# A change to a kernel

A Trainium2 kernel in raw Bass. Each change is traced through the code before it is run; then its result is given, and at the end why.

## The inputs

From the reference program:

~~~python
kernel_name = 'mk_adj_ffn_d1_adj_r2_f91e2a'
~~~

The reference program's inputs, by name, type and shape:

~~~text
x: float32 [64, 128, 384]
adj: float32 [64, 128, 128]
L0_gnn_Wq: float32 [384, 384]
L0_gnn_Wk: float32 [384, 384]
L0_gnn_Wv: float32 [384, 384]
L0_gnn_bv: float32 [384]
L0_gnn_Wo: float32 [384, 384]
L0_gnn_bo: float32 [384]
L0_ffn_router_w: float32 [4, 384]
L0_ffn_router_b: float32 [4]
L0_ffn_w1: float32 [4, 384, 768]
L0_ffn_b1: float32 [4, 768]
L0_ffn_w2: float32 [4, 768, 384]
L0_ffn_b2: float32 [4, 384]
L0_ffn_ln_g: float32 [384]
L0_ffn_ln_b: float32 [384]
~~~

## The kernel

This version passes the check below. Parts that the changes do not touch are left out, as marked.

~~~python
import math
from contextlib import ExitStack
import concourse.bass as bass
from concourse import mybir
F32 = mybir.dt.float32
F32R = mybir.dt.float32r
I32 = mybir.dt.int32
ALU = mybir.AluOpType
ACT = mybir.ActivationFunctionType
AX = mybir.AxisListType
P = 128
BANK = 512
# ... lines 13 to 18 left out
def reached(engine, semaphore, count):
    if not isinstance(count, int) or count > 0:
        engine.wait_ge(semaphore, count)
def gnn_moe_kernel(nc, x, adj, Wq, Wk, Wv, bv, Wo, bo, router_w, router_b, w1, b1, w2, b2, ln_g, ln_b, out):
    B, N, D = x.shape
    E, _, F = w1.shape
    HEAD = 32
    HEADS = D // HEAD
# ... lines 27 to 32 left out
    PTC = HEADS * N // BANK
    HPB = BANK // N
    HALF = F // 2
# ... lines 36 to 45 left out
    with ExitStack() as ctx:
        def sb(name, shape, dt=F32, to=ctx):
            return to.enter_context(nc.sbuf_tensor(name, shape, dt))
# ... lines 49 to 58 left out
        pooled = sb("pooled", [P, B, DC])
        gate = sb("gate", [P, B, K, 2])
        expert = sb("expert", [P, B, K], I32)
        st_z = sb("st_z", [P, 6])
        mv_z = sb("mv_z", [P, 2])
        rs_z = sb("rs_z", [P, 1])
        gate_col = sb("gate_col", [P, 4, 2])
        w1_lo = sb("w1_lo", [P, E, DC, F], F32R)
# ... lines 67 to 79 stand in the diff
        v_sb = [[sb(f"v_sb{p}{g}", [P, D], F32, s1) for g in range(2)] for p in range(2)]
        bv_wide = sb("bv_wide", [P, D], F32, s1)
        bo_wide = sb("bo_wide", [P, D], F32, s1)
        unused = sb("unused", [P, 256], F32, s1)
        q_t = [sb("q_t0", [P, DC, 2 * N], F32, s1)]
        k_t = [sb("k_t0", [P, DC, 2 * N], F32, s1)]
        wt_hi.append(sb("wt_hi2", [P, DC, D], F32R, s1))
# ... lines 87 to 101 left out
        pt = [sb(f"pt{c}", [P, BANK], F32, s1) for c in range(PTC)]
# ... lines 103 to 112 left out
        xu = [sb(f"xu{p}", [P, 2, 2, D], F32, s1) for p in range(2)] + xu
# ... lines 114 to 139 left out
        b1_wide = sb("b1_wide", [P, E, 2, HALF])
# ... lines 141 to 157 left out
        for name, tiles in (("unused", (unused,)), ("qk0", (q_t[0], k_t[0])), ("wv", (wt_hi[2], wt_lo[2])), ("xt1", (xt_hi[1], xt_lo[1])), ("adj", adj_in),
                            ("qk1", (q_t[1], k_t[1])), ("att0", (att[0],)), ("prob0", (prob[0],)), ("att1", (att[1],)), ("fold", (fold,)),
                            ("prob1", (prob[1],)), ("pt", pt), ("inv_t", (inv_t,)), ("inv_sum", inv_sum), ("ot0", (ot[0], ot_hi[0], ot_lo[0]))):
# ... lines 161 to 164 left out
        bank = [ps(f"bank{i}", [P, BANK]) for i in range(8)]
# ... lines 166 to 172 left out
        xu_stored = [[sem(f"xu_stored{p}{g}") for g in range(2)] for p in range(3)]
        ut_stored = [sem(f"ut_stored{g}") for g in range(2)]
        st1_done, mv1_ready = sem("st1_done"), sem("mv1_ready")
        rs1_eps, rs1_root, rs1_ready, xn_done = sem("rs1_eps"), sem("rs1_root"), sem("rs1_ready"), sem("xn_done")
# ... lines 177 to 182 left out
        pt_mm, pt_act, pt_vec = sem("pt_mm"), sem("pt_act"), sem("pt_vec")
        in_mm, inv_taken = sem("in_mm"), sem("inv_taken")
        o_mm, ot_done, ot_hi_done, ot_lo_done = sem("o_mm"), sem("ot_done"), sem("ot_hi_done"), sem("ot_lo_done")
        wo_mm, xbo_done, x1_done = sem("wo_mm"), sem("xbo_done"), sem("x1_done")
# ... lines 187 to 190 left out
        weighed_done, logit_mm, logits_taken, route_step, gap_done, tanh_gap, routed = sem("weighed_done"), sem("logit_mm"), sem("logits_taken"), sem("route_step"), sem("gap_done"), sem("tanh_gap"), sem("routed")
# ... lines 192 to 196 left out
        b1_loaded, b2_loaded, ln_loaded = sem("b1_loaded"), sem("b2_loaded"), sem("ln_loaded")
# ... lines 198 to 211 left out
        STEPS = range(-6, B + 4)
        def has(n):
            return 0 <= n < B
# ... lines 215 to 222 left out
        def stored(p):
            return (PAIRS - p + 2) // 3
        def qk_count(h):
            return 2 * (min(h, B - 3) + 3)
        def expert_steps(engine, step):
            for b in range(4):
                step(b, b % 4, b // 4)
            engine.wait_ge(routed, 2)
# ... lines 231 to 235 left out
        def every_expert_step(engine, step):
            for b in range(B + 2):
                if b == 4:
                    engine.wait_ge(routed, 2)
# ... lines 240 to 255 left out
        hid_ps, at_ps, y_ps = (bank[0:2], (bank[7], bank[6])), bank[2:4], bank[4:6]
        logit_ps = [bank[i][:, D:D + E * ROUTED] for i in (7, 5)]
        def last_job(b, k):
            return isinstance(b, int) and (b, k) == (B - 1, K - 1)
        def act_tiles(b, k):
            if last_job(b, k):
                return tuple(ut_in[i][:].rearrange("p s c n -> p (s c) n") for i in range(2)) + (hid_ps[0],)
            if isinstance(b, int) and (b, k) == (0, 0):
                return at_hi, at_lo, (bank[2], bank[5])
            return at_hi, at_lo, at_ps
        @block.sync
        def _(sp):
            def load_x(t):
                sp.dma_start(x_in[t % 2][:], x[2 * t:2 * t + 2].rearrange("g n d -> n g d")).then_inc(x_loaded[t % 2], 16)
            def load_residual(t):
                sp.dma_start(xu[t % 3][:, :, 0, :], x[2 * t:2 * t + 2].rearrange("g n d -> n g d")).then_inc(xu_loaded[t % 3], 16)
# ... lines 272 to 281 left out
            sp.dma_start(bv_wide[:], bv.rearrange("(o d) -> o d", o=1).partition_broadcast(P)).then_inc(bv_loaded, 16)
# ... lines 283 to 286 left out
            sp.dma_start(bo_wide[:], bo.rearrange("(o d) -> o d", o=1).partition_broadcast(P)).then_inc(small_loaded, 16)
            sp.dma_start(rb_wide[:], router_b.rearrange("(o d) -> o d", o=1).partition_broadcast(P)).then_inc(small_loaded, 16)
# ... lines 289 to 311 left out
            for h in STEPS:
                t = h // 2
                if h % 2 == 1 and 2 <= t + 4 < PAIRS:
                    reached(sp, xn_done, 2 * (t + 2) + 2)
                    load_x(t + 4)
                if h % 2 == 1 and 2 <= t + 1 < PAIRS:
                    for g in range(2):
                        reached(sp, xu_stored[(t + 1) % 3][g], 16 * ((t + 1) // 3))
# ... lines 320 to 330 left out
                if h == B - 1:
                    sp.wait_ge(o_mm, B - 2)
# ... lines 333 to 335 left out
                if has(n):
                    reached(sp, u_done, n + 1)
                    sp.dma_start(xu_dram[n], xu[third(n)][:, n % 2]).then_inc(xu_stored[third(n)][n % 2], 16)
# ... lines 339 to 343 left out
            for g in range(2):
                for p in range(3):
                    sp.wait_ge(xu_stored[p][g], 16 * stored(p))
# ... lines 347 to 353 left out
            sp.wait_ge(wo_mm, B)
# ... lines 355 to 365 left out
            def load_rest():
                sp.wait_ge(logit_mm, 2)
                load_xz(2, 2)
                sp.dma_start(lng_wide[:], ln_g.rearrange("(o d) -> o d", o=1).partition_broadcast(P)).then_inc(ln_loaded, 16)
                sp.dma_start(lnb_wide[:], ln_b.rearrange("(o d) -> o d", o=1).partition_broadcast(P)).then_inc(ln_loaded, 16)
            def expert_step(b, m, lap):
                if isinstance(b, int) and b == 3:
                    sp.wait_ge(routed, 2)
                    load_xz(3, 3)
                finish(b, m)
                if isinstance(b, int) and b == 0:
                    store_ut(B - 1)
                    sp.wait_ge(ut_stored[1], 16 * (B // 2))
                    sp.dma_start(b2_wide[:].rearrange("p e d -> p (e d)"), b2.rearrange("(o e) d -> o (e d)", o=1).partition_broadcast(P)).then_inc(b2_loaded, 16)
# ... lines 380 to 388 left out
        def _(pe):
# ... lines 390 to 395 left out
            def transpose_weights(m):
                pe.wait_ge(w_loaded[m], 16)
                for dc in range(DC):
# ... lines 399 to 401 left out
                    for oc in range(DC):
                        last = nc.tensor.transpose(bank[n % 4][:, oc * P:(oc + 1) * P],
                                                   w_raw[m][:, oc, dc * P:(dc + 1) * P], ident[:])
                    last.then_inc(wt_mm, 1)
            def scores(n):
# ... lines 407 to 409 left out
                reached(pe, pt_act, 2 * (n - 1))
                reached(pe, pt_vec, n - 1)
                reached(pe, pooled_done, n - 3)
                for c in range(DC):
                    for r in range(QUAD):
                        rows = slice(HEAD * r, HEAD * (r + 1))
                        last = nc.tensor.matmul(bank[r][:, c * N:(c + 1) * N], q_t[p][rows, c, cols], k_t[p][rows, c, cols],
                                                start=True, stop=True)
                last.then_inc(s_mm, 1)
            def project_qk(h):
# ... lines 420 to 426 left out
                for oc in range(DC):
                    acc = bank[4 + oc // 2][:, (oc % 2) * 2 * N:(oc % 2 + 1) * 2 * N]
# ... lines 429 to 432 left out
            def project_v(n):
                p, cols = slot(n), slice((n % 2) * N, (n % 2 + 1) * N)
                if n == 0:
                    pe.wait_ge(wt_lo_done, 3 * DC)
                if n == B - 8:
                    pe.wait_ge(logits_taken, 1)
                reached(pe, xt_lo_done, n + 1)
                reached(pe, v_done, n)
                split_product(bank[7][:, 0:D], [(xt_hi[p][:, c, cols], xt_lo[p][:, c, cols]) for c in range(DC)],
                              [(wt_hi[2][:, c, :], wt_lo[2][:, c, :]) for c in range(DC)]).then_inc(v_mm, 1)
# ... lines 443 to 448 stand in the diff
            def transpose_probs(n, c):
                reached(pe, exp_done, HEADS * n + HPB * (c + 1))
                reached(pe, max_done, QUAD * min(n + 2, B))
                if c < 2:
                    reached(pe, pt_act, 2 * (n - 1) + c + 1)
                else:
                    reached(pe, pt_vec, n)
                for i in range(HPB):
                    last = nc.tensor.transpose(bank[c][:, i * N:(i + 1) * N], prob[n % 2][:, c * HPB + i, :], ident[:])
                last.then_inc(pt_mm, 1)
            def spread_inverse(n):
                reached(pe, inv_done, n + 1)
                reached(pe, qk_done, qk_count(n + 1))
                reached(pe, inv_taken, n)
                for c in range(DC):
                    last = nc.tensor.transpose(bank[5][:, c * N:(c + 1) * N], inv_sum[n % 2][:, QUAD * c:QUAD * (c + 1)].rearrange("p h d -> p (h d)"), ident[:])
                last.then_inc(in_mm, 1)
            def attend(n):
                p, g = slot(n), n % 2
                reached(pe, pt_act, 2 * n + 2)
                reached(pe, pt_vec, n + 1)
# ... lines 470 to 472 left out
                for c in range(DC):
                    for r in range(QUAD):
                        hh, head = r * DC + c, QUAD * c + r
                        last = nc.tensor.matmul(bank[4][HEAD * r:HEAD * (r + 1), c * N:(c + 1) * N], v_sb[p][g][:, head * HEAD:(head + 1) * HEAD],
                                                pt[hh // HPB][:, (hh % HPB) * N:(hh % HPB + 1) * N], start=True, stop=True)
                last.then_inc(o_mm, 1)
            def transpose_u(n):
                reached(pe, u_done, n + 1)
                reached(pe, max_done, QUAD * min(n + 4, B))
                reached(pe, pooled_done, n)
                for c in range(DC):
                    last = nc.tensor.transpose(bank[3][:, c * N:(c + 1) * N], xu[third(n)][:, n % 2, 1, c * P:(c + 1) * P], ident[:])
                last.then_inc(ut_mm, 1)
            def transpose_x(n):
                reached(pe, xn_done, n + 1)
                reached(pe, xt_lo_done, n)
                reached(pe, x1_done, n - 6)
                for c in range(DC):
                    last = nc.tensor.transpose(bank[6][:, c * N:(c + 1) * N], xn[n % 2][:, c * P:(c + 1) * P], ident[:])
                last.then_inc(xt_mm, 1)
            def logits(half):
                pe.wait_ge(weighed_done, (half + 1) * DC)
                pe.wait_ge(const_ready, 1)
                reached(pe, logits_taken, half)
                for c in range(DC):
                    last = nc.tensor.matmul(logit_ps[half], ones[:], weighed[:, c].rearrange("p e b -> p (e b)"),
                                            start=c == 0, stop=c == DC - 1)
                last.then_inc(logit_mm, 1)
            def choice(b, k):
                i = b * K + k
                cell = expert[0:1].rearrange("p b k -> p (b k)")
                cell = cell[:, i:i + 1] if isinstance(i, int) else cell[:, bass.ds(i, 1)]
                return pe.value_load(cell, min_val=0, max_val=E - 1)
            def first_layer(b, k, m, lap, e):
                i = b * K + k
                reached(pe, ut_split, b + 1)
                for s in range(2):
                    reached(pe, hid_done, 2 * i + s - 3)
                    if isinstance(i, int) and i == 1:
                        pe.wait_ge((v_done, x1_done)[s], B)
# ... lines 513 to 518 left out
            for h in STEPS:
                if h == 0:
                    pe.wait_ge(wt_lo_done, 4 * DC)
                if has(h):
                    scores(h)
                if has_qk(h):
                    project_qk(h)
                if h == B + 1:
                    pe.wait_ge(routed, 1)
                    pe.wait_ge(w1h_loaded, 16 * E)
# ... lines 529 to 560 stand in the diff
                if h == -2:
                    transpose_weights(3)
            def transpose_act(b, k):
                i = b * K + k
                _, _, banks = act_tiles(b, k)
                if last_job(b, k):
                    pe.wait_ge(hid_done, 2 * i)
                else:
                    reached(pe, at_lo_done, 2 * i)
                for c in range(FC):
                    if c % DC == 0:
                        reached(pe, a_ready[k], 2 * b + c // DC + 1)
                        if isinstance(i, int) and i == 0:
                            pe.wait_ge((pt_vec, inv_taken)[c // DC], B)
# ... lines 575 to 594 left out
            def expert_step(b, m, lap):
                for k in range(K):
                    ahead = isinstance(b, int) and b == 0
                    first_e = choice(b, k) if graph(b, 0) and not ahead else None
                    if graph(b, -1):
                        second_e = choice(b - 1, k)
# ... lines 601 to 612 left out
                    if isinstance(b, int) and (b, k) == (1, 0):
                        logits(1)
            every_expert_step(pe, expert_step)
        @block.scalar
        def _(act):
            def round_weights(m):
                for n in range(m * DC, (m + 1) * DC):
                    act.wait_ge(wt_mm, n + 1)
                    nc.scalar.activation(wt_hi[m][:, n % DC, :], bank[n % 4][:, 0:D], ACT.Copy).then_inc(wt_hi_done, 1)
            def round_o(n):
                g = n % 2
                reached(act, ot_done, n + 1)
                reached(act, wo_mm, n - 1)
                reached(act, ot_lo_done, n - 1)
                nc.scalar.activation(flat(ot_hi[g][:]), flat(ot[g][:]), ACT.Copy).then_inc(ot_hi_done, 1)
            def round_x(n):
                p, cols = slot(n), slice((n % 2) * N, (n % 2 + 1) * N)
                reached(act, xt_mm, n + 1)
                nc.scalar.activation(xt_hi[p][:, :, cols], bank[6][:, 0:D].rearrange("p (c n) -> p c n", c=DC), ACT.Copy).then_inc(xt_hi_done, 1)
            def exps(n, quadrants):
                g = n % 2
                for r in quadrants:
                    reached(act, max_done, QUAD * n + r + 1)
                    if r == 0:
                        reached(act, pt_mm, PTC * (n - 1))
                        reached(act, guard_done, n - 1)
                    for c in range(DC):
                        hh, head = r * DC + c, QUAD * c + r
                        nc.scalar.activation(prob[g][:, hh, :], att[g][:, head, :], ACT.Exp, bias=neg_max[g][:, head:head + 1], scale=-1.0,
                                             accum_out=row_sum[g][:, head:head + 1]).then_inc(exp_done, 1)
            def normalise_x1(n):
                p, g = third(n), n % 2
                reached(act, rs2_ready, n + 1)
                reached(act, ut_mm, n - 3)
                nc.scalar.activation(xu[p][:, g, 1, :], xu[p][:, g, 0, :], ACT.Identity, bias=shift2[g][:], scale=rs2[g][:]).then_inc(u_done, 1)
            def take_qk(h):
# ... lines 649 to 651 left out
                nc.scalar.activation(to[:, 0:2, :], bank[4][:].rearrange("p (c n) -> p c n", c=2), ACT.Copy, scale=scale).then_inc(qk_done, 1)
                reached(act, qk_mm, 2 * (h + 2) + 2)
                nc.scalar.activation(to[:, 2, :], bank[5][:, 0:2 * N], ACT.Copy, scale=scale).then_inc(qk_done, 1)
            def take_probs(n, c):
                reached(act, pt_mm, PTC * n + c + 1)
                nc.scalar.activation(pt[c][:], bank[c][:], ACT.Copy).then_inc(pt_act, 1)
            def take_u(n):
                g = n % 2
                reached(act, ut_mm, n + 1)
                reached(act, ut_stored[g], 16 * (n // 2))
                nc.scalar.activation(flat(ut_out[g][:]), bank[3][:, 0:D], ACT.Copy).then_inc(ut_taken, 1)
            def take_inverse(n):
                reached(act, in_mm, n + 1)
                reached(act, ot_done, n)
                nc.scalar.activation(flat(inv_t[:]), bank[5][:, 0:D], ACT.Copy).then_inc(inv_taken, 1)
            def normalise_x(n):
# ... lines 668 to 670 left out
                nc.scalar.activation(xn[g][:], x_in[slot(n)][:, g, :], ACT.Identity, bias=shift1[g][:], scale=rs1[g][:]).then_inc(xn_done, 1)
# ... lines 672 to 679 left out
            def load_w1_hi(e):
                act.dma_start(w1_hi[:, e].bitcast(F32), w1h_dram[e]).then_inc(w1h_loaded, 16)
            def load_w2(first, last):
                cols = slice(under[first][0], under[last][1])
                act.dma_start(w2_both[:].rearrange("p h e c d -> p (h e c d)")[:, cols].bitcast(F32),
                              w2_dram.rearrange("p h e c d -> p (h e c d)")[:, cols]).then_inc(w2_loaded, 16)
            def load_under_projections(h):
                if h == FIRST + 2 * PIECES + 3:
                    for p in range(3):
# ... lines 689 to 700 stand in the diff
                    act.wait_ge(s_mm, B - 2)
                    load_w2("unused", "qk0")
            def load_under_values():
                act.wait_ge(v_mm, B)
                load_w2("wv", "xt1")
            def load_under_residuals():
# ... lines 707 to 713 stand in the diff
                act.wait_ge(exp_done, HEADS * (B - 1))
                act.wait_ge(fold_done, FOLDS * (B - 1))
                act.wait_ge(pt_mm, PTC * (B - 1))
                load_w2("adj", "prob0")
            def load_under_exps():
                act.wait_ge(exp_done, HEADS * B)
                act.wait_ge(fold_done, FOLDS * B)
                load_w2("att1", "fold")
            def load_under_probs():
                act.wait_ge(pt_mm, PTC * B)
                load_w2("prob1", "prob1")
            def load_under_attended():
                act.wait_ge(ot_done, B)
                act.wait_ge(wo_mm, B - 1)
                load_w2("pt", "ot0")
            def round_ut(b, m, lap):
                reached(act, ut_loaded[m % 2], 16 * (2 * lap + m // 2 + 1))
                nc.scalar.activation(flat(ut_in[m % 2][:, 0]), flat(ut_in[m % 2][:, 1]).bitcast(F32), ACT.Copy).then_inc(ut_rounded, 1)
# ... lines 732 to 734 left out
            def choice(b, k):
                i = b * K + k
                cell = expert[0:1].rearrange("p b k -> p (b k)")
                cell = cell[:, i:i + 1] if isinstance(i, int) else cell[:, bass.ds(i, 1)]
                return act.value_load(cell, min_val=0, max_val=E - 1)
            def activate(b, k, e):
# ... lines 741 to 747 left out
                with act.Else():
# ... lines 749 to 753 left out
                        nc.scalar.activation(half_t[:], half_t[:], ACT.Square, scale=-0.5, bias=half_col[:]).then_inc(square_done, 1)
                        act.wait_ge(square_done, i + 1)
                        nc.scalar.activation(inverse[:], half_t[:], ACT.Square, scale=SEED_G ** 0.5, bias=seed_in[:]).then_inc(seed_half, 1)
                    with act.Else():
                        for s in range(2):
                            reached(act, hid_done, 2 * i + s + 1)
                            nc.scalar.activation(hid[k][:, s], hid[k][:, s], ACT.Gelu).then_inc(a_ready[k], 1)
# ... lines 761 to 775 stand in the diff
                    round_weights(1)
                if piece(h) is not None:
                    round_piece(piece(h))
                if h == B - 4:
# ... lines 780 to 794 stand in the diff
                    load_under_projections(h)
# ... lines 796 to 818 stand in the diff
                    round_weights(0)
                if h == -3:
# ... lines 821 to 830 stand in the diff
                reached(act, gate_copied, i + 1)
                col = (m * K + k) % 4
                hi, _, banks = act_tiles(b, k)
                for s in range(2):
                    nc.scalar.activation(flat(hi[:, s * DC:(s + 1) * DC, :]), banks[s][:, 0:HALF],
                                         ACT.Copy, scale=gate_col[:, col, 1:2]).then_inc(at_hi_done, 1)
            def invert(b, k, e):
# ... lines 838 to 846 left out
            def expert_step(b, m, lap):
                for k in range(K):
                    if graph(b, 0):
                        e = choice(b, k)
                        if not isinstance(b, int) or (b, k) != (0, 0):
                            activate(b, k, e)
# ... lines 853 to 856 left out
                    if isinstance(b, int) and (b, k) == (0, 1):
                        take_u(B - 1)
# ... lines 859 to 862 left out
                    if k == 0 and graph(b, 1) and not (isinstance(b, int) and b < 1):
                        round_ut(b + 1, (m + 1) % 4, lap + (m + 1) // 4)
            expert_steps(act, expert_step)
        @block.gpsimd
        def _(pool):
# ... lines 868 to 882 left out
            def rest_of_o(n):
                g = n % 2
                reached(pool, ot_hi_done, n + 1)
                reached(pool, wo_mm, n - 1)
                nc.gpsimd.tensor_tensor(flat(ot_lo[g][:]), flat(ot[g][:]), flat(ot_hi[g][:]).bitcast(F32), ALU.subtract).then_inc(ot_lo_done, 1)
            def root1(n):
                g = n % 2
                reached(pool, mv1_ready, n + 1)
                reached(pool, xn_done, n - 1)
# ... lines 892 to 896 left out
            def root2(n):
                g = n % 2
                reached(pool, mv2_ready, n + 1)
                reached(pool, u_done, n - 1)
                nc.gpsimd.tensor_scalar(rs2[g][:], mv2[g][:, 1:2], EPS, None, ALU.add).then_inc(rs2_eps, 1)
                pool.wait_ge(rs2_eps, n + 1)
                nc.gpsimd.tensor_tensor(rs2[g][:], rs2[g][:], neg_half[:], ALU.pow).then_inc(rs2_root, 1)
                pool.wait_ge(rs2_root, n + 1)
                nc.gpsimd.tensor_scalar(shift2[g][:], mv2[g][:, 0:1], rs2[g][:], -1.0, ALU.mult, ALU.mult).then_inc(rs2_ready, 1)
# ... lines 906 to 917 left out
            def guard_sums(n):
                reached(pool, folded_done, n + 1)
                nc.gpsimd.tensor_scalar(pad[:], folded[:], 0.0, HUGE, ALU.is_equal, ALU.mult).then_inc(pad_done, 1)
                reached(pool, exp_done, HEADS * (n + 1))
                reached(pool, inv12_done, n)
                pool.wait_ge(pad_done, n + 1)
                nc.gpsimd.tensor_tensor(guarded[:], pad[:], row_sum[n % 2][:], ALU.add).then_inc(guard_done, 1)
            def add_output_bias(n):
# ... lines 926 to 932 stand in the diff
                    guard_sums(h - 1)
                if h == 2:
                    pool.wait_ge(small_loaded, 16 * (2 + DC))
                if has(h - 2):
                    add_output_bias(h - 2)
                if has(h - 3):
                    root2(h - 3)
                if has(h):
# ... lines 941 to 946 stand in the diff
                    reached_before(pool, mv_z_ready, b - 1)
                    nc.gpsimd.tensor_scalar(rs_z[:], mv_z[:, 1:2], EPS, None, ALU.add).then_inc(rs_z_eps, 1)
                    reached(pool, rs_z_eps, b - 1)
                    nc.gpsimd.tensor_tensor(rs_z[:], rs_z[:], neg_half[:], ALU.pow).then_inc(rs_z_ready, 1)
                if graph(b, -1):
                    if isinstance(b, int) and b == 1:
                        pool.wait_ge(ln_loaded, 32)
# ... lines 954 to 960 left out
        def _(dve):
            def rest_of_weights(m):
                for n in range(m * DC, (m + 1) * DC):
                    dve.wait_ge(wt_hi_done, n + 1)
                    nc.vector.tensor_tensor(wt_lo[m][:, n % DC, :], bank[n % 4][:, 0:D],
                                            wt_hi[m][:, n % DC, :].bitcast(F32), ALU.subtract).then_inc(wt_lo_done, 1)
            def add_bias_and_max(n, quadrants):
                p, g = slot(n), n % 2
                for r in quadrants:
# ... lines 970 to 975 left out
                    for c in range(DC):
                        head = QUAD * c + r
                        last = nc.vector.tensor_tensor_reduce(out=att[g][:, head, :], in0=bank[r][:, c * N:(c + 1) * N], in1=adj_in[p][:, g, :],
# ... lines 979 to 981 left out
            def rest_of_x(n):
                p, cols = slot(n), slice((n % 2) * N, (n % 2 + 1) * N)
                reached(dve, xt_hi_done, n + 1)
                nc.vector.tensor_tensor(xt_lo[p][:, :, cols], bank[6][:, 0:D].rearrange("p (c n) -> p c n", c=DC),
                                        xt_hi[p][:, :, cols].bitcast(F32), ALU.subtract).then_inc(xt_lo_done, 1)
            def greatest_part(n):
                reached(dve, fold_done, FOLDS * (n + 1))
                reached(dve, extreme_done, n + 1)
                reached(dve, pad_done, n)
                nc.vector.tensor_reduce(folded[:], part[:], AX.X, ALU.max).then_inc(folded_done, 1)
            def invert_sums(n):
                g = n % 2
                reached(dve, guard_done, n + 1)
                nc.vector.reciprocal(inverse_sum[:], guarded[:]).then_inc(inv12_done, 1)
                dve.wait_ge(inv12_done, n + 1)
                nc.vector.tensor_reduce(inv_sum[g][:], inverse_sum[:].rearrange("p (h o i) -> p h o i", o=1, i=1).to_broadcast([P, HEADS, HEAD, 1]),
                                        AX.X, ALU.max).then_inc(inv_done, 1)
            def residual(n):
                p, g = third(n), n % 2
                reached(dve, wo_mm, n + 1)
                reached(dve, xbo_done, n + 1)
                nc.vector.tensor_tensor(xu[p][:, g, 0, :], bank[6][:, 0:D], xu[p][:, g, 0, :], ALU.add).then_inc(x1_done, 1)
                dve.wait_ge(x1_done, n + 1)
                reached(dve, rs2_ready, n - 1)
# ... lines 1006 to 1015 stand in the diff
                reached(dve, rs1_ready, n - 1)
                nc.vector.bn_stats(st1[g][:], x_in[p][:, g, :]).then_inc(st1_done, 1)
                dve.wait_ge(st1_done, n + 1)
                nc.vector.bn_aggr(mv1[g][:], st1[g][:]).then_inc(mv1_ready, 1)
            def sum_nodes(n):
                reached(dve, ut_taken, n + 1)
                nc.vector.tensor_reduce(pooled[:, n, :], bank[3][:, 0:D].rearrange("p (c n) -> p c n", c=DC), AX.X, ALU.add).then_inc(pooled_done, 1)
            def divide(n):
                g = n % 2
                reached(dve, o_mm, n + 1)
                reached(dve, inv_taken, n + 1)
                reached(dve, ot_lo_done, n - 1)
                nc.vector.tensor_tensor(flat(ot[g][:]), bank[4][:, 0:D], flat(inv_t[:]), ALU.mult).then_inc(ot_done, 1)
                if n >= B - 3:
                    dve.wait_ge(ot_done, n + 1)
                    reached(dve, wo_mm, n - 1)
                    nc.vector.tensor_copy(flat(ot_hi[g][:]), flat(ot[g][:])).then_inc(ot_hi_done, 1)
                    dve.wait_ge(ot_hi_done, n + 1)
                    nc.vector.tensor_tensor(flat(ot_lo[g][:]), flat(ot[g][:]), flat(ot_hi[g][:]).bitcast(F32), ALU.subtract).then_inc(ot_lo_done, 1)
            def take_v(n):
# ... lines 1036 to 1038 left out
                nc.vector.tensor_tensor(v_sb[slot(n)][n % 2][:], bank[7][:, 0:D], bv_wide[:], ALU.add).then_inc(v_done, 1)
# ... lines 1040 to 1043 left out
            def rest_of_ut(b, m, lap):
                reached(dve, ut_rounded, b + 1)
                raw_half = flat(ut_in[m % 2][:, 1])
                nc.vector.tensor_tensor(raw_half, raw_half.bitcast(F32), flat(ut_in[m % 2][:, 0]).bitcast(F32), ALU.subtract).then_inc(ut_split, 1)
# ... lines 1048 to 1088 left out
            def route_gates(half):
# ... lines 1090 to 1093 left out
                nc.vector.tensor_tensor(gate[:, graphs, :, 1], gate[:, graphs, :, 0], factor[:, 0].rearrange("p k b -> p b k"), ALU.mult).then_inc(routed, 1)
            def choice(b, k):
                i = b * K + k
                cell = expert[0:1].rearrange("p b k -> p (b k)")
                cell = cell[:, i:i + 1] if isinstance(i, int) else cell[:, bass.ds(i, 1)]
                return dve.value_load(cell, min_val=0, max_val=E - 1)
            def take_hidden(b, k, m, lap, e):
                i = b * K + k
                col = (m * K + k) % 4
                g = gate[:].rearrange("p b k f -> p (b k f)")
                g = g[:, 2 * i:2 * i + 2] if isinstance(i, int) else g[:, bass.ds(i * 2, 2)]
                reached(dve, h_mm, i + 1)
                for s in range(2):
                    nc.vector.tensor_tensor(hid[k][:, s], hid_ps[k][s][:, 0:HALF],
                                            b1_wide[:].rearrange("p e s f -> p (e s f)")[:, bass.ds(e * F + s * HALF, HALF)],
                                            ALU.add).then_inc(hid_done, 1)
                nc.vector.tensor_copy(gate_col[:, col, :], g).then_inc(gate_copied, 1)
            def route_first_half(step):
# ... lines 1112 to 1115 left out
                if step == 2:
                    route_rest()
                if step == 3:
                    route_greatest(0, 1)
                if step == 4:
                    route_expert(0, 1)
                if step == 5:
# ... lines 1123 to 1129 stand in the diff
                    add_bias_and_max(h, (0, 1))
                if has(h + 4):
                    rest_of_x(h + 4)
                if h == -3:
                    rest_of_weights(1)
                    rest_of_weights(2)
                if has(h):
# ... lines 1137 to 1169 stand in the diff
                    weigh(0)
                if h == B - 11:
# ... lines 1172 to 1177 stand in the diff
                hi, lo, banks = act_tiles(b, k)
                for s in range(2):
                    reached(dve, at_hi_done, 2 * i + s + 1)
                    reached(dve, gate_copied, i + 1)
                    nc.vector.scalar_tensor_tensor(out=flat(lo[:, s * DC:(s + 1) * DC, :]), in0=banks[s][:, 0:HALF],
                                                   scalar=gate_col[:, col, 1:2], in1=flat(hi[:, s * DC:(s + 1) * DC, :]).bitcast(F32),
                                                   op0=ALU.mult, op1=ALU.subtract).then_inc(at_lo_done, 1)
            def add_output_bias(b, k, m, lap, e):
                i = b * K + k
                col = (m * K + k) % 4
                z = xz[m][:, 1, :]
                reached(dve, xz_loaded[m], 16 * (lap + 1))
                reached(dve, gate_copied, i + 1)
                reached(dve, bias_done, i)
                nc.vector.scalar_tensor_tensor(out=z, in0=b2_wide[:].rearrange("p e d -> p (e d)")[:, bass.ds(e * D, D)],
                                               scalar=gate_col[:, col, 0:1], in1=z, op0=ALU.mult, op1=ALU.add).then_inc(bias_done, 1)
# ... lines 1194 to 1256 left out
            def expert_step(b, m, lap):
                experts = []
                for k in range(K):
                    if graph(b, 0):
                        experts.append(choice(b, k))
                        if not isinstance(b, int) or b > 0:
                            take_hidden(b, k, m, lap, experts[k])
                    if k == 0 and graph(b, -2):
                        add_experts(b - 2, (m - 2) % 4)
                    if isinstance(b, int) and (b, k) in ((1, 1), (2, 0)):
                        if b == 1:
                            dve.wait_ge(b2_loaded, 16)
                        for late in range(K):
                            add_output_bias(b - 1, late, b - 1, 0, choice(b - 1, late))
                    if k == 1:
                        for late in range(K):
                            if graph(b, 0) and (not isinstance(b, int) or b > 1):
                                add_output_bias(b, late, m, lap, experts[late])
# ... lines 1275 to 1282 left out
                    if isinstance(b, int) and (b, k) == (0, 1):
                        sum_nodes(B - 1)
# ... lines 1285 to 1287 left out
                    if k == 0 and graph(b, 1) and not (isinstance(b, int) and b < 1):
                        rest_of_ut(b + 1, (m + 1) % 4, lap + (m + 1) // 4)
# ... lines 1290 to 1308 left out
~~~

## The check

Each version is built for the chip and then run in the instruction-level simulator with its race detector on. The run must end, and the outputs must be finite and agree with the reference within bounds. A version can fail by a data race, a semaphore race, a deadlock, NaN or inf, wrong values, a read of memory that it has not written, or a refusal by the build. The simulator fills memory that was never written with NaN and refuses most reads of bytes that still belong to an earlier tile.

## Change 1, to the kernel above

~~~diff
--- before.py
+++ after.py
@@ -67,13 +67,13 @@
         s1 = ExitStack()
         stage_hi = [sb(f"stage_hi{p}", [P, HALF], F32R, s1) for p in range(3)]
         stage_lo = [sb(f"stage_lo{p}", [P, D], F32R, s1) for p in range(3)]
-        xu = [sb("xu2", [P, 2, 2, D], F32, s1)]
+        x_in = [sb(f"x_in{p}", [P, 2, D], F32, s1) for p in range(2)]
         sb("free", [P, 768], F32, s1)
         wt_hi, wt_lo = [], []
         for m in range(2):
             wt_hi.append(sb(f"wt_hi{m}", [P, DC, D], F32R, s1))
             wt_lo.append(sb(f"wt_lo{m}", [P, DC, D], F32R, s1))
-        x_in = [sb(f"x_in{p}", [P, 2, D], F32, s1) for p in range(2)]
+        xu = [sb("xu2", [P, 2, 2, D], F32, s1)]
         xt_hi = [sb("xt_hi0", [P, DC, 2 * N], F32R, s1)]
         xt_lo = [sb("xt_lo0", [P, DC, 2 * N], F32R, s1)]
         xn = [sb(f"xn{g}", [P, D], F32, s1) for g in range(2)]
@@ -443,6 +443,7 @@
             def project_o(n):
                 reached(pe, ot_lo_done, n + 1)
                 reached(pe, xt_lo_done, min(n + 7, B))
+                reached(pe, x1_done, n)
                 g = n % 2
                 split_product(bank[6][:, 0:D], [(ot_hi[g][:, c, :], ot_lo[g][:, c, :]) for c in range(DC)],
                               [(wt_hi[3][:, c, :], wt_lo[3][:, c, :]) for c in range(DC)]).then_inc(wo_mm, 1)
@@ -529,32 +530,36 @@
                     pe.wait_ge(piece_lo, PIECES)
                     pe.wait_ge(pt_act, 2 * B)
                     first_layer(0, 0, 0, 0, choice(0, 0))
+                    project_o(B - 1)
+                    transpose_u(B - 3)
                 if h == B + 2:
                     first_layer(0, 1, 0, 0, choice(0, 1))
-                if has(h - 2) and h != B:
-                    project_o(h - 2)
-                if has(h - 1):
-                    transpose_probs(h - 1, 0)
-                    transpose_probs(h - 1, 1)
+                    transpose_u(B - 2)
                 if h == B:
-                    transpose_probs(B - 1, 2)
+                    for c in range(PTC):
+                        transpose_probs(B - 1, c)
                     project_o(B - 2)
-                if has(h - 3) and h not in (B, B + 2):
-                    transpose_u(h - 3)
-                if has(h - 1) and h != B:
-                    transpose_probs(h - 1, 2)
-                if has(h - 1):
-                    spread_inverse(h - 1)
-                if has(h + 2):
-                    project_v(h + 2)
-                if h == B - 11:
-                    logits(0)
-                if has(h - 1):
-                    attend(h - 1)
-                if h == B:
-                    transpose_u(B - 3)
-                if has(h + 5):
-                    transpose_x(h + 5)
+                    spread_inverse(B - 1)
+                    attend(B - 1)
+                if h < B:
+                    if has(h - 2):
+                        project_o(h - 2)
+                    if has(h - 1):
+                        transpose_probs(h - 1, 0)
+                        transpose_probs(h - 1, 1)
+                    if has(h - 3):
+                        transpose_u(h - 3)
+                    if has(h - 1):
+                        transpose_probs(h - 1, 2)
+                        spread_inverse(h - 1)
+                    if has(h + 2):
+                        project_v(h + 2)
+                    if h == B - 11:
+                        logits(0)
+                    if has(h - 1):
+                        attend(h - 1)
+                    if has(h + 5):
+                        transpose_x(h + 5)
                 if h == -4:
                     transpose_weights(1)
                     transpose_weights(2)
@@ -689,12 +694,13 @@
                         act.wait_ge(hi_stored[p], 16 * (2 * PIECES // 3))
                         act.wait_ge(lo_stored[p], 16 * (PIECES // 3))
                     load_w1_hi(0)
+                if h == B - 5:
+                    act.wait_ge(xn_done, B)
+                    load_w1_hi(1)
                 if h == B - 4:
-                    act.wait_ge(xn_done, B)
                     act.wait_ge(v_mm, B - 2)
                     act.wait_ge(qk_mm, 2 * B - 2)
                     load_w1_hi(2)
-                    act.dma_start(b1_wide[:].rearrange("p e s f -> p (e s f)"), b1.rearrange("(o e) f -> o (e f)", o=1).partition_broadcast(P)).then_inc(b1_loaded, 16)
                 if h == B - 3:
                     act.wait_ge(qk_mm, 2 * B)
                     load_w1_hi(3)
@@ -707,7 +713,7 @@
                 for g in range(2):
                     act.wait_ge(xu_stored[2][g], 16 * stored(2))
                 act.wait_ge(ut_mm, B - 4)
-                load_w1_hi(1)
+                act.dma_start(b1_wide[:].rearrange("p e s f -> p (e s f)"), b1.rearrange("(o e) f -> o (e f)", o=1).partition_broadcast(P)).then_inc(b1_loaded, 16)
             def load_under_scores():
                 act.wait_ge(s_mm, B)
                 act.wait_ge(max_done, QUAD * B)
@@ -761,15 +767,11 @@
                         act.sem_inc(tanh_done, 2)
                         act.sem_inc(square_done, 1)
                         act.sem_inc(seed_half, 1)
-            for h in STEPS:
+            for h in range(STEPS.start, B - 1):
                 if h == B - 2:
                     load_under_values()
-                if h == B + 1:
-                    load_under_attended()
                 if 0 <= h - 2 < B - 3:
                     round_o(h - 2)
-                if h == B:
-                    nc.scalar.preload_act_table(ACT.Gelu)
                 if has(h + 4):
                     round_x(h + 4)
                 if h == -3:
@@ -780,15 +782,7 @@
                     tanh_of_gap(0)
                 if has(h):
                     exps(h, (0, 1))
-                if h == B - 1:
-                    exps(h, (2, 3))
-                if h == B + 2:
-                    act.wait_ge(routed, 1)
-                    act.wait_ge(wo_mm, B)
-                    for g in range(2):
-                        act.wait_ge(xu_stored[0][g], 16 * stored(0))
-                    activate(0, 0, choice(0, 0))
-                if has(h - 3) and h != B:
+                if has(h - 3):
                     normalise_x1(h - 3)
                 if has_qk(h):
                     take_qk(h)
@@ -796,23 +790,10 @@
                 if has(h - 1):
                     take_probs(h - 1, 0)
                     take_probs(h - 1, 1)
-                if h == B:
+                if has(h - 3):
+                    take_u(h - 3)
+                if has(h - 1):
                     take_inverse(h - 1)
-                    normalise_x1(h - 3)
-                if h == B - 1:
-                    load_under_residuals()
-                    load_under_scores()
-                    round_ut(0, 0, 0)
-                if h == B:
-                    round_ut(1, 1, 0)
-                if h == B:
-                    load_under_probs()
-                if has(h - 3) and h not in (B, B + 2):
-                    take_u(h - 3)
-                if has(h - 1) and h != B:
-                    take_inverse(h - 1)
-                if h == B:
-                    take_u(B - 3)
                 if has(h + 5):
                     normalise_x(h + 5)
                 if h == -5:
@@ -821,10 +802,33 @@
                     round_weights(2)
                 if h == -2:
                     round_weights(3)
-                if has(h) and h != B - 1:
+                if has(h):
                     exps(h, (2, 3))
-                if h == B - 1:
-                    load_under_exps()
+            normalise_x1(B - 4)
+            load_under_residuals()
+            exps(B - 1, (0, 1, 2, 3))
+            take_inverse(B - 2)
+            load_under_scores()
+            take_probs(B - 1, 0)
+            take_probs(B - 1, 1)
+            take_u(B - 4)
+            load_under_exps()
+            round_ut(0, 0, 0)
+            load_under_probs()
+            nc.scalar.preload_act_table(ACT.Gelu)
+            take_inverse(B - 1)
+            round_ut(1, 1, 0)
+            normalise_x1(B - 3)
+            load_under_attended()
+            normalise_x1(B - 2)
+            take_u(B - 3)
+            act.wait_ge(routed, 1)
+            act.wait_ge(wo_mm, B)
+            for g in range(2):
+                act.wait_ge(xu_stored[0][g], 16 * stored(0))
+            activate(0, 0, choice(0, 0))
+            normalise_x1(B - 1)
+            take_u(B - 2)
             def split_act_hi(b, k, m):
                 i = b * K + k
                 reached(act, at_mm, i + 1)
@@ -926,7 +930,7 @@
                 p, g = third(n), n % 2
                 reached(pool, xu_loaded[p], 16 * (pair(n) // 3 + 1))
                 nc.gpsimd.tensor_tensor(xu[p][:, g, 0, :], xu[p][:, g, 0, :], bo_wide[:], ALU.add).then_inc(xbo_done, 1)
-            for h in STEPS:
+            for h in range(STEPS.start, B):
                 if 0 <= h - 2 < B - 3:
                     rest_of_o(h - 2)
                 if has(h - 1):
@@ -941,6 +945,12 @@
                     fold_scores(h)
                 if has(h + 6):
                     root1(h + 6)
+            add_output_bias(B - 2)
+            guard_sums(B - 1)
+            root2(B - 3)
+            add_output_bias(B - 1)
+            root2(B - 2)
+            root2(B - 1)
             pool.wait_ge(routed, 1)
             def expert_step(b, m, lap):
                 if graph(b, -2):
@@ -1006,10 +1016,9 @@
                 nc.vector.bn_stats(st2[g][:], xu[p][:, g, 0, :]).then_inc(st2_done, 1)
                 dve.wait_ge(st2_done, n + 1)
                 nc.vector.bn_aggr(mv2[g][:], st2[g][:]).then_inc(mv2_ready, 1)
-            def take_probs(n):
-                c = PTC - 1
+            def take_probs(n, c=PTC - 1):
                 reached(dve, pt_mm, PTC * n + c + 1)
-                nc.vector.tensor_copy(pt[c][:], bank[c][:]).then_inc(pt_vec, 1)
+                nc.vector.tensor_copy(pt[c][:], bank[c][:]).then_inc(pt_act if c < 2 else pt_vec, 1)
             def input_stats(n):
                 p, g = slot(n), n % 2
                 reached(dve, x_loaded[p], 16 * (pair(n) // 2 + 1))
@@ -1123,7 +1132,7 @@
                     route_factors()
                 if step == 6:
                     route_gates(0)
-            for h in STEPS:
+            for h in range(STEPS.start, B - 1):
                 if h == -4:
                     rest_of_weights(0)
                 if has(h):
@@ -1137,33 +1146,21 @@
                     add_bias_and_max(h, (2, 3))
                 if has(h - 1):
                     invert_sums(h - 1)
-                if h == B + 1:
-                    dve.wait_ge(routed, 1)
-                    dve.wait_ge(o_mm, B)
-                    dve.wait_ge(b1_loaded, 16)
-                    take_hidden(0, 0, 0, 0, choice(0, 0))
-                if h == B + 2:
-                    dve.wait_ge(xbo_done, B)
-                    take_hidden(0, 1, 0, 0, choice(0, 1))
                 if has(h - 2):
                     residual(h - 2)
                 if has(h - 1):
                     take_probs(h - 1)
-                if h in (B, B + 1):
-                    rest_of_ut(h - B, h - B, 0)
                 if has(h + 6):
                     input_stats(h + 6)
                 if h == -2:
                     rest_of_weights(3)
-                if has(h - 3) and h not in (B, B + 2):
+                if has(h - 3):
                     sum_nodes(h - 3)
                 if piece(h) is not None:
                     rest_of_piece(piece(h))
                 route_first_half(h - (B - 10))
                 if has(h - 1):
                     divide(h - 1)
-                if h == B:
-                    sum_nodes(B - 3)
                 if has(h + 2):
                     take_v(h + 2)
                 if h == B - 12:
@@ -1172,6 +1169,28 @@
                     route_logits(0)
                 if has(h):
                     greatest_part(h)
+            add_bias_and_max(B - 1, (0, 1, 2, 3))
+            invert_sums(B - 2)
+            for c in range(PTC):
+                take_probs(B - 2, c)
+            residual(B - 3)
+            divide(B - 2)
+            greatest_part(B - 1)
+            take_probs(B - 1)
+            invert_sums(B - 1)
+            rest_of_ut(0, 0, 0)
+            sum_nodes(B - 4)
+            residual(B - 2)
+            divide(B - 1)
+            rest_of_ut(1, 1, 0)
+            dve.wait_ge(routed, 1)
+            dve.wait_ge(o_mm, B)
+            dve.wait_ge(b1_loaded, 16)
+            take_hidden(0, 0, 0, 0, choice(0, 0))
+            residual(B - 1)
+            sum_nodes(B - 3)
+            take_hidden(0, 1, 0, 0, choice(0, 1))
+            sum_nodes(B - 2)
             def split_act_lo(b, k, m):
                 i = b * K + k
                 col = (m * K + k) % 4
~~~

### Trace

1. Hunks in order.
   - `x_in` and `xu2` swap places in the stack.
   - PE `project_o` gains `reached(pe, x1_done, n)`. Its tail steps h>=B are regrouped (banks 0-6, `pt_mm`, `wo_mm`, `in_mm`, `o_mm`, `ut_mm`).
   - ACT `load_w1_hi(1)` moves to h==B-5 behind `xn_done`, and the b1 DMA moves into `load_under_residuals`.
   - The ACT, Pool and DVE loops are cut short and continued by straight-line tails.
   - DVE `take_probs(n, c)` may now increment `pt_act`.
   - The wait `dve.wait_ge(xbo_done, B)` disappears.

2. Swap of tiles. `xu2` is [P,2,2,D], 4D floats; the two `x_in` tiles of 2D are also 4D. The exchange shifts no other tile. `to[:, 0:2]` with `to[:, 2]` gives DC=3, so D=384; a half `flat(lo[s*DC..])` against `0:HALF` gives HALF=384 and F=768. From the start of `s1`: stage_hi 1152 + stage_lo 1152 = 2304 floats, which is one `w1_hi` expert (3*768). The next 2304 are 1536 + free 768, expert 1. The two weight pairs are experts 2 and 3. Then 1536 + xt_hi0 768 + xt_lo0 768 = 3072, the size of `b1_wide`. The placement lines are left out, but the old waits match this map: w1_hi(1) waited for `xu_stored[2]`, and b1 for `xn_done` and `v_mm`.

3. Does w1_hi(1) land on a live `x_in`? It waits `xn_done, B`. Every normalise_x has read `x_in` by then, and bn_stats finished before it through `rs1_ready`. normalise_x(B-1) is issued at h=B-6, so ACT does not wait for itself. The DRAM source needs the `hi_stored` waits at h==FIRST+2*PIECES+3; FIRST and PIECES are left out, so whether that step is at most B-5 is not shown.

4. Does b1 land on a live `xu2` or slot-0 xt? `load_under_residuals` waits `xu_stored[2]` fully and `ut_mm, B-4`. xt0 is covered by `v_mm, B-2` and `qk_mm, 2*B-2`, run earlier by ACT at h==B-4. DVE still waits `b1_loaded, 16` before reading, so this closes.

5. Can two engines' increments of `pt_act` be confused? ACT's loop ends at h=B-2 with take_probs(B-3), total 2(B-2). DVE adds two for B-2, and ACT two for B-1, total 2B. DVE's first needs `pt_mm` of (B-2,0), which PE issues after attend(B-3) waited 2(B-2), so all of ACT's earlier increments are in. ACT's (B-1,0) needs `pt_mm` PTC(B-1)+1, which follows attend(B-2) and its waits `pt_act` 2(B-1), `pt_vec` B-1. Only DVE's two can satisfy that. The counts are ordered. The same chain orders the pt tiles and banks 0-2: matmuls complete in program order, so `pt_mm` also proves the preceding attend has read pt.

6. PE at h=B-1: scores(B-1) wants `pt_act` 2(B-2), `pt_vec` B-2, `pooled_done` B-4, all from DVE and ACT loop trips through B-2. project_o(B-3) wants `ot_lo_done` B-2 (DVE divide(B-3), trip B-2) and `x1_done` B-3 (residual(B-4)). transpose_probs(B-2,0) wants `max_done` 4B: DVE's tail begins with add_bias_and_max(B-1), which needs those scores. transpose_u(B-4) wants `u_done` B-3: ACT's first tail line, fed by Pool root2(B-4) in trip B-1. Pool's guard_sums(B-2) ahead of it needs greatest_part(B-2), done. No cycle here.

7. ACT next: residual load, exps(B-1), take_inverse(B-2). The last needs spread_inverse(B-2), fed by DVE invert_sums(B-2), second in DVE's tail. load_under_scores waits `pt_mm` PTC(B-1), given by transposes of B-2. DVE: take_probs(B-2, 0..2), residual(B-3) (wo_mm B-2, xbo_done B-2 from Pool trip B-1), divide(B-2) (o_mm B-1, inv_taken B-1), greatest_part(B-1). Each producer is already reachable.

8. PE at h=B: the three transposes of B-1, project_o(B-2) (`ot_lo_done` B-1 from divide(B-2), `x1_done` B-2 from residual(B-3)), spread_inverse(B-1), attend(B-1). The spread needs invert_sums(B-1), then Pool guard_sums(B-1), preceded only by add_output_bias(B-2). attend needs ACT's two and DVE's c=2 copy, both issued before either engine blocks on attend. Closed.

9. ACT round_ut(0) and round_ut(1) wait `ut_loaded`, and round_ut(1) now precedes normalise_x1(B-3). SP's load lines are left out; could SP queue the second load behind a store that waits `u_done` B-2? The visible `if h == B - 1: sp.wait_ge(o_mm, B - 2)` comes before that trip's store, which suggests loading there, but the lines do not show it.

10. Final stretch. DVE rest_of_ut(0), sum_nodes(B-4), residual(B-2), divide(B-1), rest_of_ut(1), take_hidden(0,0). PE first_layer(0,0) needs `ut_split` 1 and `pt_act` 2B, then project_o(B-1) needs `x1_done` B-1, then transpose_u(B-3) needs `u_done` B-2. ACT reaches normalise_x1(B-3) through root2, and (B-2) through `ot_done` B and root2, without needing that transpose_u. take_u(B-3) follows. activate(0,0) waits `wo_mm` B and `xu_stored[0]`. The old order ran load_under_residuals with B-3 unnormalised, so slot 2 ends before the pair B-4,B-3; that pair is therefore slot 0 and the last pair slot 1. Both graphs are normalised before activate.

11. Was removing `xbo_done, B` safe? residual(B-1) stands ahead of take_hidden(0,1) and itself waits `xbo_done` n+1=B. first_layer(0,1) waits `x1_done` B before bank 6, given by that residual. transpose_u(B-2) needs `pooled_done` B-2, from sum_nodes(B-3), ahead of take_hidden(0,1) on DVE. normalise_x1(B-1) gets root2(B-1). No cycle.

12. Bank 6: project_o(B-1) overwrites what residual(B-2) reads; `x1_done` n closes it. The Trainium skill says PSUM must be guarded by bank and quadrant across engines, and that holds here. The Gelu preload follows the last Exp; only Copy comes between, which the skill says is filler in every set.

13. No fault was met. The riskiest new access is DVE sharing `pt_act` with ACT, closed by attend(B-2)'s `reached(pe, pt_act, 2 * n + 2)`. Residual doubt lies in the unseen FIRST/PIECES and SP load positions. The forecast is a pass.

Verdict before the run: it passes the check (chance of passing: 77 in 100).

### Result

The version passed the check. It also gave the right result on a Trainium2 chip.

## Why change 1 passed

A near version failed with a data race:

~~~text
PsumBankConflict: PSUM bank conflict (core 0): DVE READ(bank6) and the earlier PE WRITE(bank6) both use PSUM bank 6, partitions 0-31, and nothing orders them: the earlier instruction is PE instruction #5766 and engine DVE is only synchronized with PE instructions through #5757.
Prior Instruction I-9142 :  PE Matmult out=[dt.float32@bank6_set:[[512, 128], [1, 384]]] in=[dt.float32r@wt_hi3_set+768:[[1152, 128], [1, 384]], dt.float32r@ot_lo0_set+256:[[384, 128], [1, 128]]] start_tensor_calc=False stop_tensor_calc=True tile_size=(128, 128) tile_position=(0, 0)  update:S[wo_mm]++1
[cut]
~~~

From that version to this one:

~~~diff
--- before.py
+++ after.py
@@ -444,4 +444,5 @@
                 reached(pe, ot_lo_done, n + 1)
                 reached(pe, xt_lo_done, min(n + 7, B))
+                reached(pe, x1_done, n)
                 g = n % 2
                 split_product(bank[6][:, 0:D], [(ot_hi[g][:, c, :], ot_lo[g][:, c, :]) for c in range(DC)],
@@ -1173,9 +1174,9 @@
             for c in range(PTC):
                 take_probs(B - 2, c)
+            residual(B - 3)
             divide(B - 2)
             greatest_part(B - 1)
             take_probs(B - 1)
             invert_sums(B - 1)
-            residual(B - 3)
             rest_of_ut(0, 0, 0)
             sum_nodes(B - 4)
~~~

The tight place is bank 6, which PE fills with `split_product(bank[6][:, 0:D], ...)` in `project_o` and DVE reads in `residual`. In this version `project_o(n)` first does `reached(pe, x1_done, n)`, so graph n's product is not written until the n-th `x1_done`, given by `residual(n - 1)`, has fired. DVE meets that in time: `residual(B - 3)` stands before `divide(B - 2)`, and `divide(B - 2)` itself makes, in its branch `if n >= B - 3:`, the `ot_lo` that `project_o(B - 2)` waits for.

The near version lacks that wait and puts `residual(B - 3)` after `invert_sums(B - 1)`. There `divide(B - 2)` can release `project_o(B - 2)` while `residual(B - 3)` has not yet read bank 6. The message fits: a DVE read of bank6 against a PE write from `ot_lo0` and `wt_hi3` that updates `wo_mm`, with DVE synchronized only through an earlier PE instruction. The pair is likely `residual(B - 3)` and `project_o(B - 2)`; the message does not name the graphs. The rule, that two engines on one bank and quadrant must be ordered, is in the message and in the Trainium skill's PSUM page.

The trace in hindsight. The forecast was right. Step 12 decided it, naming bank 6 and closing it with `x1_done`; steps 7 and 8 show that `residual(B - 3)` precedes `divide(B - 2)`, so the new wait does not deadlock. Step 13 called the shared `pt_act` the riskiest access, but the near run broke at bank 6.

Step 10 holds: `take_u(B - 3)` needs PE's `transpose_u(B - 3)`, which waits `u_done` of B-2, and `normalise_x1(B - 3)` gives that earlier on ACT. The printed lines show no step of the trace to be false.

Steps 2, 3 and 9 rest on left-out placement, `FIRST`, `PIECES` and SP load lines; the pass settles those doubts for the simulator, and the chip run gave the right result.

To carry over. When a tail is reordered across engines that share a PSUM bank, check that each new write of the bank waits, directly or through a chain, for the last reader's semaphore, and that this reader does not itself wait for anything behind that write.
